# A change to a kernel

A Trainium2 kernel in Tile for eight cores. Each change is traced through the code before it is run; then its result is given, and at the end why.

## The inputs

From the reference program:

~~~python
kernel_name = 'mk_macaron_d1_jaxref_r8_c641a3'
~~~

The reference program's inputs, by name, type and shape, before any split over the cores:

~~~text
L0_attn_x: bfloat16 [4, 1024, 128]
L0_attn_gamma: bfloat16 [128]
L0_attn_w_q: bfloat16 [128, 1024]
L0_attn_w_kv: bfloat16 [128, 2048]
L0_attn_null_kv: bfloat16 [16, 4, 64]
L0_attn_q_scale: bfloat16 [64]
L0_attn_k_scale: bfloat16 [64]
L0_attn_w_out: bfloat16 [1024, 128]
L0_ffn_Wc: bfloat16 [128, 32, 4]
L0_ffn_bc: bfloat16 [32, 4]
L0_ffn_W1: bfloat16 [32, 4, 128, 32]
L0_ffn_b1: bfloat16 [32, 4, 32]
L0_ffn_W2: bfloat16 [32, 4, 128, 32]
L0_ffn_b2: bfloat16 [32, 4, 128]
~~~

## The kernel

This version passes the check below.

~~~python
import contextlib
import math
import ml_dtypes
import numpy as np
import concourse.bass as bass
from concourse import mybir
from concourse.libnrt import PhysicalAddress, get_dma_mask_from_physical, logical_to_physical_core_id
from concourse.kernels.custom_comms.operand import DstId, remote_transfer
from concourse.kernels.custom_comms.subchip_allgather import NODE, plan
from concourse.masks import make_identity
A = mybir.AluOpType
F = mybir.ActivationFunctionType
AX = mybir.AxisListType
BF = mybir.dt.bfloat16
FP = mybir.dt.float32
NPBF = ml_dtypes.bfloat16
HEADS, DH, N, D = 16, 64, 1024, 128
SLOTS, PAIRS = 8, 4
KR = DH + 6
EPS = 1e-5
NEG = -1e30
GROUPS = [list(range(8))]
def input_shard_spec():
    return {
        "L0_attn_x": (("core_a", "core_b"), "hbm", None),
        "L0_ffn_W1": (("core_a", "core_b", "hbm"), None, None, None),
        "L0_ffn_W2": (("core_a", "core_b", "hbm"), None, None, None),
    }
def _slopes():
    start = 2.0 ** (-(2.0 ** (-(math.log2(HEADS) - 3.0))))
    return np.array([start * start**i for i in range(HEADS)], dtype=np.float32).astype(np.float64)
def _split3(v):
    hi = v.astype(NPBF)
    r = v - hi.astype(np.float64)
    mid = r.astype(NPBF)
    lo = (r - mid.astype(np.float64)).astype(NPBF)
    return np.stack([hi, mid, lo], axis=-1)
AUG = PAIRS * 8 * 2 * 2 * 6
C_MASK, C_M16, C_SEL, C_NUL, C_END = AUG, AUG + 128, AUG + 144, AUG + 272, AUG + 278
def _tables():
    sl = _slopes()
    tab = np.zeros((2, 128, C_END), NPBF)
    p = np.arange(128)
    for h in range(2):
        aug = np.ones((128, PAIRS, 8, 2, 2, 6), NPBF)
        for s in range(SLOTS):
            for u in range(8):
                pos = _split3(sl[2 * s + h] * (128.0 * u + p))
                aug[:, s // 2, u, 0, s % 2, 3:6] = pos
                aug[:, s // 2, u, 1, s % 2, 0:3] = -pos
        tab[h, :, :AUG] = aug.reshape(128, AUG)
        tab[h, :, C_MASK:C_M16] = np.where(p[:, None] > p[None, :], NEG, 0.0).astype(NPBF)
        row = np.arange(128)
        tab[h, :, C_M16:C_SEL] = ((row[:, None] // 2) % 16 == np.arange(16)[None]).astype(NPBF)
        for k in range(2):
            for s in range(SLOTS):
                r = k * 8 + s
                tab[h, r, C_SEL:C_NUL] = ((row // 32 == s // 2) & (row // 16 % 2 == s % 2) & (row % 2 == k)).astype(NPBF)
                tab[h, r, C_NUL : C_NUL + 3] = 1.0
                tab[h, r, C_NUL + 3 : C_END] = _split3(np.array(sl[2 * s + h] * (k - 2.0)))
    tie = np.zeros((128, 512), NPBF)
    tie[0] = 1.0
    tie[1:4] = np.tile(_split3(np.linspace(0.0, 1e-6, 32, dtype=np.float32).astype(np.float64)).T, (1, 16))
    oh = np.zeros((128, 32, 64), NPBF)
    oh[np.arange(32), np.arange(32)] = 1.0
    return tab, tie, oh.reshape(128, 2048), np.zeros((64, SLOTS * N), NPBF)
def _pair_exchange(tc, nc, name, out, sends):
    with tc.collective(replica_groups=GROUPS, shared_outs=[out], sems=1, stream=name) as cc:
        (sem,) = cc.sems
        for arm in tc.SwitchCoreId([mybir.EngineType.Pool], n=NODE):
            me = plan(2, arm.node_id_4 & 1)[arm.pa.phys]
            tr = []
            for par, w in enumerate(me.writes):
                pa = PhysicalAddress.from_phys(w.dst)
                src, dst = sends(me.rank, par)
                tr.append(
                    remote_transfer(
                        dst_ids=[DstId(rid=pa.rid, pnc=pa.pnc)],
                        dma_engine_mask=w.engines,
                        remote_sem=sem.sem,
                        src=src,
                        dst=dst,
                    )
                )
            cc.remote_dma_fused(tr)
        cc.wait_inc(sem, 16, acquire=[out])
def _send_to_first(tc, nc, x, obuf):
    with tc.collective(replica_groups=GROUPS, shared_outs=[obuf[:]], sems=1, stream="o") as cc:
        (sem,) = cc.sems
        for arm in tc.SwitchCoreId([mybir.EngineType.Pool], n=NODE):
            rank = arm.logical % 8
            chip = [
                logical_to_physical_core_id(arm.logical - rank + r, arm.node_id_4 & 1, trn_type="TRN2") for r in range(8)
            ]
            assert chip[rank] == arm.pa.phys
            pa = PhysicalAddress.from_phys(chip[0])
            cc.remote_dma_fused(
                [
                    remote_transfer(
                        dst_ids=[DstId(rid=pa.rid, pnc=pa.pnc)],
                        dma_engine_mask=get_dma_mask_from_physical(chip[rank], chip[0]),
                        remote_sem=sem.sem,
                        src=x,
                        dst=obuf[rank].rearrange("(t p) d -> p t d", p=128),
                    )
                ]
            )
            if rank == 0:
                total = sum(get_dma_mask_from_physical(c, chip[0]).bit_count() for c in chip)
                cc.wait_inc(sem, total, acquire=[obuf[:]])
def kernel(tc, ins, outs):
    nc = tc.nc
    tab_np, tie_np, oh_np, zer_np = _tables()
    tab_dr = nc.inline_tensor(tab_np, name="const_tab")
    tie_dr = nc.inline_tensor(tie_np, name="tie_tab")
    oh_dr = nc.inline_tensor(oh_np, name="oh_tab")
    zer_dr = nc.inline_tensor(zer_np, name="zer_tab")
    pid = nc.partition_id()
    half = pid % 2
    with (
        tc.sbuf_pool(name="cst", bufs=1) as cst,
        tc.sbuf_pool(name="wrk", bufs=1) as wrk,
        tc.sbuf_pool(name="rot", bufs=2) as rot,
    ):
        x0 = cst.tile([128, 4, 128], BF, name="x0")
        w1l = cst.tile([128, 512], BF, name="w1l")
        w2l = cst.tile([128, 512], BF, name="w2l")
        xv = ins["L0_attn_x"][0].rearrange("(t p) d -> p t d", p=128)
        nc.sync.dma_start(out=x0[:, 0:2], in_=xv[:, 0:2])
        nc.scalar.dma_start(out=x0[:, 2:4], in_=xv[:, 2:4])
        nc.scalar.dma_start(
            out=w2l[:].rearrange("p (e f) -> p e f", f=32), in_=ins["L0_ffn_W2"].rearrange("e s d f -> d (e s) f")
        )
        nc.sync.dma_start(
            out=w1l[:].rearrange("p (e f) -> p e f", f=32), in_=ins["L0_ffn_W1"].rearrange("e s d f -> d (e s) f")
        )
        nc.scalar.preload_act_table_set("natural_log_exp_and_others")
        order = contextlib.ExitStack()
        order.enter_context(tc.manual_schedule(engines={mybir.EngineType.Pool}))
        ident = cst.tile([128, 128], BF, name="ident")
        make_identity(nc, ident[:])
        wc = cst.tile([128, 128], BF, name="wc")
        nc.sync.dma_start(out=wc[:], in_=ins["L0_ffn_Wc"].rearrange("d e s -> d (e s)"))
        lbc = cst.tile([128, 128], BF, name="lbc")
        nc.vector.memset(lbc[:], 0.0)
        nc.vector.memset(lbc[0:4], 1.0)
        nc.sync.dma_start(out=lbc[0:1], in_=ins["L0_ffn_bc"].rearrange("(o e) s -> o (e s)", o=1))
        tie = cst.tile([128, 512], BF, name="tie")
        nc.scalar.dma_start(out=tie[:], in_=tie_dr[:])
        b1 = cst.tile([128, 128], BF, name="b1")
        nc.vector.memset(b1[:], 0.0)
        nc.sync.dma_start(out=b1[0:32], in_=ins["L0_ffn_b1"].rearrange("e s f -> e (s f)"))
        onehot = cst.tile([128, 2048], BF, name="onehot")
        nc.sync.dma_start(out=onehot[:], in_=oh_dr[:])
        b2 = cst.tile([128, 128], BF, name="b2")
        nc.sync.dma_start(out=b2[:], in_=ins["L0_ffn_b2"].rearrange("e s d -> (e s) d"))
        epst = cst.tile([128, 2], FP, name="epst")
        nc.vector.memset(epst[:, 0:1], EPS)
        nc.vector.memset(epst[:, 1:2], EPS * EPS)
        hb = cst.tile([128, 32, 4, 16], BF, name="hb")
        nc.vector.memset(hb[:], 0.0)
        KA = cst.tile([128, SLOTS, N], BF, name="KA")
        QA = cst.tile([128, SLOTS, N], BF, name="QA")
        w1 = cst.tile([128, 8, 512], BF, name="w1")
        w2 = cst.tile([128, 8, 512], BF, name="w2")
        w2t = cst.tile([128, 512], BF, name="w2t")
        with tc.psum_pool(name="psw", bufs=1) as psw:
            pw = psw.tile([128, 4, 128], BF, name="pw")
            for e in range(4):
                nc.tensor.transpose(pw[:, e, :], w2l[:, e * 128 : (e + 1) * 128], ident[:])
            nc.scalar.copy(w2t[:], pw[:].rearrange("p e d -> p (e d)"))
        with tc.collective(replica_groups=GROUPS, shared_outs=[w1[:], w2[:]], sems=2, stream="w") as cc:
            s1, s2 = cc.sems
            n1 = cc.remote_dma_broadcast_einops(w1[:], w1l[:], remote_sem=s1, repeat="R p f -> S p R f")
            n2 = cc.remote_dma_broadcast_einops(w2[:], w2t[:], remote_sem=s2, repeat="R p f -> S p R f")
            cc.wait_inc(s1, n1, acquire=[w1[:]])
            cc.wait_inc(s2, n2, acquire=[w2[:]])
        w1f = w1[:].rearrange("p r f -> p (r f)")
        w2f = w2[:].rearrange("p r f -> p (r f)")
        def head_cols(ap2):
            return ap2.rearrange("c (s t d) -> c s t d", t=2, d=DH)[:, :, bass.ds(half, 1), :].rearrange("c s o d -> c s (o d)")
        wkq = cst.tile([128, 2, 512], BF, name="wkq")
        wv = cst.tile([128, 512], BF, name="wv")
        for t, src in (
            (wkq[:, 0], ins["L0_attn_w_kv"][:, 0:1024]),
            (wkq[:, 1], ins["L0_attn_w_q"][:, :]),
            (wv[:], ins["L0_attn_w_kv"][:, 1024:2048]),
        ):
            nc.sync.dma_start(out=t.rearrange("c (s d) -> c s d", d=DH), in_=head_cols(src))
        gam = cst.tile([128, 1], BF, name="gam")
        nc.sync.dma_start(out=gam[:], in_=ins["L0_attn_gamma"].rearrange("(d o) -> d o", o=1))
        tab = cst.tile([128, C_END], BF, name="tab")
        nc.sync.dma_start(out=tab[:], in_=tab_dr[bass.ds(half, 1)].rearrange("o p c -> (o p) c"))
        qs = cst.tile([64, 2], BF, name="qs")
        nc.sync.dma_start(out=qs[:, 0:1], in_=ins["L0_attn_q_scale"].rearrange("(d o) -> d o", o=1))
        nc.sync.dma_start(out=qs[:, 1:2], in_=ins["L0_attn_k_scale"].rearrange("(d o) -> d o", o=1))
        nkv = cst.tile([16, 2, DH], BF, name="nkv")
        nv = ins["L0_attn_null_kv"].rearrange("(s t) (k c) d -> k t s (c d)", t=2, c=2)
        for k in range(2):
            nc.sync.dma_start(
                out=nkv[8 * k : 8 * k + 8].rearrange("s c d -> s (c d)"),
                in_=nv[k, bass.ds(half, 1)].rearrange("o s f -> (o s) f"),
            )
        wo = cst.tile([128, PAIRS, 128], BF, name="wo")
        wov = ins["L0_attn_w_out"].rearrange("(p l t d) m -> l t d p m", l=2, t=2, d=DH)
        for l in range(2):
            nc.sync.dma_start(
                out=wo[64 * l : 64 * l + 64],
                in_=wov[l, bass.ds(half, 1)].rearrange("o d p m -> (o d) p m"),
            )
        for t in (KA, QA):
            nc.sync.dma_start(out=t[64:128].rearrange("p s n -> p (s n)"), in_=zer_dr[:])
        def consts():
            nc.gpsimd.tensor_copy(gamf[:], gam[:])
            nc.gpsimd.memset(NK[:], 0.0)
            nc.gpsimd.memset(pn[:], 0.0)
            nc.gpsimd.memset(ones[:], 1.0)
            nc.gpsimd.tensor_copy(
                KQB[:, :, :, DH:KR], tab[:, 0:AUG].rearrange("p (a b) -> p a b", b=6).rearrange("p (q a) b -> p q a b", q=PAIRS)
            )
            nc.gpsimd.memset(vaug[:, :, :, DH : DH + 1], 1.0)
            nc.gpsimd.memset(c8[:], 1.0)
            qsf = cst.tile([64, 2], FP, name="qsf")
            nc.gpsimd.tensor_copy(qsf[:], qs[:])
            nc.gpsimd.tensor_tensor(c8[0:64], qsf[:, 0:1], qsf[:, 1:2], op=A.mult)
            nc.gpsimd.tensor_scalar(c8[0:64], c8[0:64], 8.0, None, op0=A.mult)
            nsq = cst.tile([16, DH], FP, name="nsq")
            nc.gpsimd.tensor_tensor(nsq[:], nkv[:, 0], nkv[:, 0], op=A.mult)
            nss = cst.tile([16, 1], FP, name="nss")
            w = DH // 2
            while w:
                o = nsq[:, 0:w] if w > 1 else nss[:]
                nc.gpsimd.tensor_tensor(o, nsq[:, 0:w], nsq[:, w : 2 * w], op=A.add)
                w //= 2
            nc.gpsimd.tensor_scalar_max(nss[:], nss[:], 1e-24)
            nmh = cst.tile([16, 1], FP, name="nmh")
            nc.gpsimd.memset(nmh[:], -0.5)
            nc.gpsimd.tensor_tensor(nss[:], nss[:], nmh[:], op=A.pow)
            ntok = cst.tile([16, KR], BF, name="ntok")
            nc.gpsimd.tensor_scalar(ntok[:, 0:DH], nkv[:, 0], nss[:, 0:1], None, op0=A.mult)
            nc.gpsimd.tensor_copy(ntok[:, DH:KR], tab[0:16, C_NUL:C_END])
            nvb = cst.tile([16, DH + 1], BF, name="nvb")
            nc.gpsimd.memset(nvb[:], 1.0)
            nc.gpsimd.tensor_copy(nvb[:, 0:DH], nkv[:, 1])
            return ntok, nvb
        def null_consts(ntok, nvb, bankP):
            bk = bankP([128, 16], BF)
            nc.tensor.transpose(bk[0:KR, :], ntok[:], ident[0:16, 0:16])
            nc.vector.tensor_copy(NK[0:KR, :], bk[0:KR, :])
            bk = bankP([128, DH + 1])
            nc.tensor.matmul(bk[:], lhsT=tab[0:16, C_SEL:C_NUL], rhs=nvb[:], start=True, stop=True)
            vb = cst.tile([128, DH + 1], BF, name="vb")
            nc.vector.tensor_copy(vb[:], bk[:])
            nc.gpsimd.tensor_tensor(
                VN[:].rearrange("r l t d -> r (l t) d"),
                vb[:].unsqueeze(1).broadcast_to((128, 16, DH + 1)),
                tab[:, C_M16:C_SEL].unsqueeze(2).broadcast_to((128, 16, DH + 1)),
                op=A.mult,
            )
        KQB = cst.tile([128, PAIRS, 32, KR], BF, name="KQB")
        vaug = cst.tile([128, 8, SLOTS, DH + 1], BF, name="vaug")
        NK = cst.tile([128, 16], BF, name="NK")
        VN = cst.tile([128, 2, 8, DH + 1], BF, name="VN")
        pn = cst.tile([128, PAIRS, 128], BF, name="pn")
        PNT = cst.tile([128, PAIRS, 128], BF, name="PNT")
        c8 = cst.tile([128, 1], FP, name="c8")
        ones = cst.tile([128, 1], BF, name="ones")
        gamf = cst.tile([128, 1], FP, name="gamf")
        def ffn_banks(ps):
            return [
                lambda shape, dt=FP, tag=tag, n=n: ps.tile(shape, dt, tag=tag, name="b" + tag, bufs=n)
                for tag, n in (("A", 2), ("L", 2), ("O", 2), ("P", 2))
            ]
        bankA = bankL = bankO = bankP = None
        def layernorm(x, name, twice):
            st = wrk.tile([128, 4, nc.vector.BN_STATS_DIM], FP, name=name + "st")
            mv = wrk.tile([128, 4, 2], FP, name=name + "mv")
            for t in range(4):
                nc.vector.bn_stats(st[:, t, :], x[:, t, :])
                nc.vector.bn_aggr(mv[:, t, :], st[:, t, :])
            r = wrk.tile([128, 4], FP, name=name + "r")
            if twice:
                nc.scalar.activation(r[:], mv[:, :, 1], F.Ln, scale=1.0 + EPS, bias=epst[:, 1:2])
            else:
                nc.scalar.activation(r[:], mv[:, :, 1], F.Ln, bias=epst[:, 0:1])
            nc.scalar.activation(r[:], r[:], F.Exp, scale=-0.5)
            xh = wrk.tile([128, 4, 128], BF, name=name + "xh")
            for t in range(4):
                nc.vector.tensor_scalar(
                    xh[:, t, :], x[:, t, :], mv[:, t, 0:1], r[:, t : t + 1], op0=A.subtract, op1=A.mult
                )
            return xh
        def transpose4(src, bank):
            for t in range(4):
                nc.tensor.transpose(bank[:, t, :], src[:, t, :], ident[:])
        def ffn(x, out, name):
            xh = layernorm(x, name, False)
            pl = bankA([128, 512])
            nc.tensor.matmul(pl[:], lhsT=lbc[:], rhs=tie[:], start=True, stop=False, skip_group_check=True)
            pt = bankA([128, 4, 128], BF)
            transpose4(xh, pt)
            xT = wrk.tile([128, 4, 128], BF, name=name + "xT")
            nc.vector.tensor_copy(xT[:], pt[:])
            first = []
            def bias1(q, bk):
                nc.tensor.matmul(
                    bk[:].rearrange("p e s n -> p (e s n)"),
                    lhsT=b1[:],
                    rhs=onehot[:, q * 512 : (q + 1) * 512],
                    start=True,
                    stop=False,
                    skip_group_check=True,
                )
                first.append(bk)
            mx = wrk.tile([128, 16], FP, name=name + "mx")
            pmT = wrk.tile([128, 4, 128], BF, name=name + "pmT")
            pm = wrk.tile([128, 4, 128], BF, name=name + "pm")
            for h in range(2):
                c = slice(256 * h, 256 * h + 256)
                nc.tensor.matmul(
                    pl[:, c],
                    lhsT=wc[:],
                    rhs=xT[:, 2 * h : 2 * h + 2].rearrange("p t c -> p (t c)"),
                    start=False,
                    stop=True,
                    skip_group_check=True,
                )
            pp = bankA([128, 4, 128], BF)
            for q in range(2):
                bias1(q, bankL([128, 8, 4, 16]))
            pt2 = wrk.tile([128, 128, 16], BF, name=name + "pt2")
            gk = [(bankO if g % 2 == 0 else bankP)([128, 4, 128]) for g in range(4)]
            for h in range(2):
                c = slice(256 * h, 256 * h + 256)
                g8 = slice(8 * h, 8 * h + 8)
                t2 = slice(2 * h, 2 * h + 2)
                lg = pl[:, c].rearrange("p (n t) -> p n t", t=32)
                nc.vector.tensor_reduce(mx[:, g8], lg, axis=AX.X, op=A.max)
                nc.vector.tensor_tensor(
                    pmT[:, t2].rearrange("p a (g t) -> p (a g) t", t=32),
                    lg,
                    mx[:, g8].unsqueeze(2).broadcast_to((128, 8, 32)),
                    op=A.is_equal,
                )
                for t in range(2):
                    nc.tensor.transpose(pp[:, 2 * h + t, :], pmT[:, 2 * h + t, :], ident[:])
                nc.scalar.copy(pm[:, t2], pp[:, t2])
            for h in range(2):
                for t in range(2 * h, 2 * h + 2):
                    for g in range(4):
                        nc.tensor.matmul(
                            gk[g][:, t, :],
                            lhsT=xh[32 * g : 32 * g + 32, t, :],
                            rhs=pm[32 * g : 32 * g + 32, t, :],
                            start=True,
                            stop=True,
                            tile_position=(32 * g, 0),
                        )
                for g in range(4):
                    eng = nc.vector.tensor_copy if g % 2 == 0 else nc.scalar.copy
                    eng(
                        pt2[:, :, 4 * g + 2 * h : 4 * g + 2 * h + 2].rearrange("d e t -> d t e"),
                        gk[g][:, 2 * h : 2 * h + 2],
                    )
            rps = wrk.tile([128, 16, 128], BF, name=name + "rps")
            for q in range(4):
                if q >= 2:
                    bias1(q, bankA([128, 8, 4, 16]))
                bk = first[q]
                for e in range(8):
                    ee = 8 * q + e
                    nc.tensor.matmul(
                        bk[:, e].rearrange("p s n -> p (s n)"),
                        lhsT=w1f[:, ee * 128 : (ee + 1) * 128],
                        rhs=pt2[:, 4 * ee : 4 * ee + 4, :].rearrange("p s n -> p (s n)"),
                        start=False,
                        stop=(e == 7),
                        skip_group_check=True,
                    )
                for s in range(4):
                    o = hb[32 * s : 32 * s + 32, 8 * q : 8 * q + 8, s, :]
                    i = bk[32 * s : 32 * s + 32, :, s, :]
                    if q % 2 == 0:
                        nc.vector.tensor_scalar_max(o, i, 0.0)
                    else:
                        nc.scalar.activation(o, i, F.Relu)
            for q in range(4):
                b2k = (bankO if q % 2 == 0 else bankP)([128, 8, 4, 16])
                for e in range(8):
                    ee = 8 * q + e
                    nc.tensor.matmul(
                        b2k[:, e].rearrange("p s n -> p (s n)"),
                        lhsT=w2f[:, ee * 128 : (ee + 1) * 128],
                        rhs=hb[:, ee].rearrange("p s n -> p (s n)"),
                        start=True,
                        stop=True,
                    )
                eng = nc.vector.tensor_copy if q % 2 == 0 else nc.scalar.copy
                eng(
                    rps[:, :, 32 * q : 32 * q + 32].rearrange("d n e -> d e n"),
                    b2k[:].rearrange("p e s n -> p (e s) n"),
                )
            rts = wrk.tile([128, 16, 128], BF, name=name + "rts")
            for h in range(4):
                bk = bankL([128, 4, 128], BF)
                for j in range(4):
                    nc.tensor.transpose(bk[:, j, :], rps[:, 4 * h + j, :], ident[:])
                eng = nc.vector.tensor_copy if h % 2 == 0 else nc.scalar.copy
                eng(rts[:, 4 * h : 4 * h + 4, :], bk[:])
            res = bankP([128, 4, 128])
            for t in range(4):
                nc.tensor.matmul(
                    res[:, t, :], lhsT=pmT[:, t, :], rhs=b2[:], start=(t == 0), stop=False, skip_group_check=True
                )
            for t in range(4):
                for g in range(4):
                    nc.tensor.matmul(
                        res[32 * g : 32 * g + 32, t, :],
                        lhsT=pmT[:, t, 32 * g : 32 * g + 32],
                        rhs=rts[:, 4 * g + t, :],
                        start=False,
                        stop=True,
                        tile_position=(0, 32 * g),
                        skip_group_check=True,
                    )
            for t in range(4):
                nc.vector.scalar_tensor_tensor(out[:, t], res[:, t], 0.5, x[:, t], op0=A.mult, op1=A.add)
        x1 = wrk.tile([128, 4, 128], FP, name="x1")
        with tc.psum_pool(name="psf1", bufs=1) as ps:
            bankA, bankL, bankO, bankP = ffn_banks(ps)
            ffn(x0, x1, "f1")
            ntok, nvb = consts()
            order.close()
            xn = layernorm(x1, "at", True)
            pt = bankA([128, 4, 128], BF)
            transpose4(xn, pt)
            xTo = wrk.tile([128, 512], BF, name="xTo")
            nc.vector.tensor_scalar(xTo[:], pt[:].rearrange("p t c -> p (t c)"), gamf[:, 0:1], None, op0=A.mult)
            XT = wrk.tile([128, 2, 512], BF, name="XT")
            _pair_exchange(tc, nc, "x1", XT[:], lambda me, dst: (xTo[:], XT[:, me, :]))
            XTf = XT[:].rearrange("p h c -> p (h c)")
        OT = wrk.tile([128, PAIRS, N], BF, name="OT")
        rl = wrk.tile([128, PAIRS, 2, 2, 4], FP, name="rl")
        part = wrk.tile([128, 2, 4, 128], BF, name="part")
        def out_proj(qb, bk):
            for t in range(4):
                for p in range(PAIRS):
                    c = qb * 512 + t * 128
                    nc.tensor.matmul(
                        bk[:, t, :], lhsT=OT[:, p, c : c + 128], rhs=wo[:, p, :], start=(p == 0), stop=(p == PAIRS - 1)
                    )
            return bk
        def out_part(qb, bk, eng):
            eng(part[:, qb], bk[:])
        xa = wrk.tile([128, 4, 128], FP, name="xa")
        def guarded(ps):
            with tc.For_i(0, PAIRS, 1) as p:
                for t in range(8):
                    On = rot.tile([128, 2, DH], BF, name="gOn")
                    c = slice(t * 128, t * 128 + 128)
                    w = c.stop
                    for l in range(2):
                        s = bass.ds(2 * p + l, 1)
                        S = ps.tile([128, 1024], FP, name="gS")
                        Sn = ps.tile([128, 2], FP, name="gSn")
                        for k in range(0, w, 512):
                            e = min(k + 512, w)
                            nc.tensor.matmul(
                                S[:, k:e], lhsT=QA[:, s, c].rearrange("r o c -> r (o c)"), rhs=KA[:, s, k:e].rearrange("r o c -> r (o c)"), start=True, stop=e < w, skip_group_check=True
                            )
                        nc.tensor.matmul(
                            S[:, c], lhsT=tab[:, C_MASK:C_M16], rhs=ident[:], start=False, stop=True, skip_group_check=True
                        )
                        nc.tensor.matmul(Sn[:], lhsT=QA[:, s, c].rearrange("r o c -> r (o c)"), rhs=NK[:].rearrange("r (k s) -> r k s", s=8)[:, :, s].rearrange("r k o -> r (k o)"), start=True, stop=True)
                        m = rot.tile([128, 2], FP, name="gm")
                        nc.vector.tensor_reduce(m[:, 0:1], S[:, 0:w], axis=AX.X, op=A.max)
                        nc.vector.tensor_reduce(m[:, 1:2], Sn[:], axis=AX.X, op=A.max)
                        nm = rot.tile([128, 1], FP, name="gnm")
                        nc.vector.tensor_reduce(nm[:], m[:], axis=AX.X, op=A.max)
                        nc.vector.tensor_scalar(nm[:], nm[:], -1.0, None, op0=A.mult)
                        P = rot.tile([128, 9, 128], BF, name="gP")
                        nc.gpsimd.memset(P[:, t + 1, :], 0.0)
                        nc.scalar.activation(
                            P[:, 0 : t + 1, :].rearrange("q k j -> q (k j)"), S[:, 0:w], F.Exp, bias=nm[:, 0:1]
                        )
                        j = bass.ds(32 * p + 16 * l + 2 * t, 2)
                        nc.scalar.activation(P[:, t + 1, j], Sn[:], F.Exp, bias=nm[:, 0:1])
                        O = ps.tile([128, DH + 1], FP, name="gO")
                        for k0 in range(0, t + 2, 4):
                            ks = range(k0, min(k0 + 4, t + 2))
                            bt = ps.tile([128, 4, 128], BF, name="gbt")
                            for k in ks:
                                nc.tensor.transpose(bt[:, k - k0, :], P[:, k, :], ident[:])
                            PT = rot.tile([128, 4, 128], BF, name="gPT")
                            nc.scalar.copy(PT[:, 0 : len(ks)], bt[:, 0 : len(ks)])
                            for k in ks:
                                nc.tensor.matmul(
                                    O[:],
                                    lhsT=PT[:, k - k0, :],
                                    rhs=vaug[:, k, s, :].rearrange("k o d -> k (o d)") if k <= t else VN[:, l, t, :],
                                    start=(k == 0),
                                    stop=(k == t + 1),
                                )
                        r = rot.tile([128, 1], FP, name="gr")
                        nc.vector.reciprocal(r[:], O[:, DH : DH + 1])
                        nc.vector.tensor_scalar(On[:, l, :], O[:, 0:DH], r[:, 0:1], None, op0=A.mult)
                    bt = ps.tile([128, 128], BF, name="gbo")
                    nc.tensor.transpose(bt[:], On[:].rearrange("q l d -> q (l d)"), ident[:])
                    nc.vector.tensor_copy(OT[:, bass.ds(p, 1), c].rearrange("r o c -> r (o c)"), bt[:])
            for qb in range(2):
                out_part(qb, out_proj(qb, ps.tile([128, 4, 128], FP, name="gpo")), nc.vector.tensor_copy)
        with tc.psum_pool(name="psa", bufs=1) as ps:
            def bankS():
                return ps.tile([128, 512], FP, tag="S", name="bS", bufs=3)
            def bankO(shape, dt=FP):
                return ps.tile(shape, dt, tag="O", name="bO", bufs=2)
            def bankP(shape, dt=FP):
                return ps.tile(shape, dt, tag="P", name="bP", bufs=3)
            def prep_v(u, bk, eng):
                nc.tensor.matmul(bk[:], lhsT=XTf[:, u * 128 : (u + 1) * 128], rhs=wv[:], start=True, stop=True)
                eng(vaug[:, u, :, 0:DH], bk[:].rearrange("p (s d) -> p s d", d=DH))
            unit = {}
            def proj(p, uu, bk):
                for i in range(2):
                    u = 2 * uu + i
                    nc.tensor.matmul(
                        bk[:, 4 * i : 4 * i + 4, :].rearrange("p a d -> p (a d)"),
                        lhsT=XTf[:, u * 128 : (u + 1) * 128],
                        rhs=wkq[:, :, p * 128 : (p + 1) * 128],
                        start=True,
                        stop=True,
                    )
            def unit_a(p, uu, bk=None):
                if bk is None:
                    bk = bankP([128, 8, DH])
                proj(p, uu, bk)
                sq = rot.tile([128, 8, DH], FP, name="sq", bufs=3)
                nc.scalar.activation(sq[:], bk[:], F.Square)
                unit[p, uu] = (bk, sq)
            def unit_norm(p, uu):
                unit_sum(p, uu)
                unit_rsqrt(p, uu)
            def unit_sum(p, uu):
                bk, sq = unit[p, uu]
                ss = rot.tile([128, 8], FP, name="ss", bufs=4)
                nc.vector.tensor_reduce(ss[:], sq[:], axis=AX.X, op=A.add)
                nc.vector.tensor_scalar_max(ss[:], ss[:], 1e-24)
                unit[p, uu] = (bk, ss)
            def unit_rsqrt(p, uu):
                ss = unit[p, uu][1]
                nc.scalar.activation(ss[:], ss[:], F.Ln)
                nc.scalar.activation(ss[:], ss[:], F.Exp, scale=-0.5)
            def unit_scale(p, uu):
                bk, rr = unit.pop((p, uu))
                nc.vector.tensor_tensor(
                    KQB[:, p, 8 * uu : 8 * uu + 8, 0:DH], bk[:], rr[:].unsqueeze(2).broadcast_to((128, 8, DH)), op=A.mult
                )
            def unit_b(p, uu, bk=None, on_act=False):
                if bk is None:
                    bk = bankP([128, 2, 2, 2, 128], BF)
                for kq in range(2):
                    for l in range(2):
                        for i in range(2):
                            nc.tensor.transpose(
                                bk[0:KR, kq, l, i, :], KQB[:, p, 8 * uu + 4 * i + 2 * kq + l, :], ident[:]
                            )
                c = slice(uu * 256, uu * 256 + 256)
                ko, ki = KA[0:KR, 2 * p : 2 * p + 2, c], bk[0:KR, 0].rearrange("r l i c -> r l (i c)")
                if on_act:
                    nc.scalar.copy(ko, ki)
                else:
                    nc.vector.tensor_copy(ko, ki)
                qo, qi = QA[0:KR, 2 * p : 2 * p + 2, c], bk[0:KR, 1].rearrange("r l i c -> r l (i c)")
                if on_act:
                    nc.scalar.activation(qo, qi, F.Copy, scale=c8[0:KR, 0:1])
                else:
                    nc.vector.tensor_scalar(qo, qi, c8[0:KR, 0:1], None, op0=A.mult)
            def null_a(p, qb):
                bk = bankP([128, 2, 4, 2])
                for l in range(2):
                    s = 2 * p + l
                    for t in range(4):
                        c = qb * 512 + t * 128
                        nc.tensor.matmul(
                            bk[:, l, t, :], lhsT=QA[:, s, c : c + 128], rhs=NK[:, s :: 8], start=True, stop=True
                        )
                nc.scalar.activation(
                    pn[:, p, 32 * p : 32 * p + 32].rearrange("q (l t k) -> q l t k", l=2, k=2)[:, :, 4 * qb : 4 * qb + 4, :],
                    bk[:],
                    F.Exp,
                )
            def null_b(p, qb):
                bt = bankP([128, 128], BF)
                nc.tensor.transpose(bt[:], pn[:, p, :], ident[:])
                nc.vector.tensor_copy(PNT[:, p, :], bt[:])
            steps = [(p, qb, u) for p in range(PAIRS) for qb in range(2) for u in range(4 * qb + 3, -1, -1)]
            live = {}
            def emit_s(i):
                p, qb, u = steps[i]
                q0 = qb * 512
                c0 = max(0, 128 * u - q0)
                w = 512 - c0
                diag = 128 * u >= q0
                Ps = []
                for l in range(2):
                    S = bankS()
                    s = 2 * p + l
                    m = diag and p == 0
                    nc.tensor.matmul(
                        S[:, 0:w],
                        lhsT=KA[:, s, u * 128 : (u + 1) * 128],
                        rhs=QA[:, s, q0 + c0 : q0 + 512],
                        start=True,
                        stop=not m,
                        skip_group_check=True,
                    )
                    if m:
                        nc.tensor.matmul(
                            S[:, 0:128],
                            lhsT=ident[:],
                            rhs=tab[:, C_MASK:C_M16],
                            start=False,
                            stop=True,
                            skip_group_check=True,
                        )
                    P = rot.tile([128, 512], BF, name="P", bufs=8)
                    nc.scalar.activation(P[:, 0:w], S[:, 0:w], F.Exp)
                    if diag and p > 0:
                        nc.gpsimd.affine_select(
                            P[:, 0:128],
                            P[:, 0:128],
                            pattern=[[1, 128]],
                            compare_op=A.is_ge,
                            fill=0.0,
                            base=0,
                            channel_multiplier=-1,
                        )
                    Ps.append(P)
                live[i] = (Ps, c0)
            def emit_pv(i):
                p, qb, u = steps[i]
                Ps, c0 = live.pop(i)
                if u == 4 * qb + 3:
                    O = [bankO([128, 4, DH + 1]) for _ in range(2)]
                    live["O"] = O
                    for l in range(2):
                        nc.tensor.matmul(
                            O[l][:].rearrange("q t d -> q (t d)"),
                            lhsT=PNT[:, p, :],
                            rhs=VN[:, l, 4 * qb : 4 * qb + 4, :].rearrange("r t d -> r (t d)"),
                            start=True,
                            stop=False,
                            skip_group_check=True,
                        )
                O = live["O"]
                for l in range(2):
                    for t in range(c0 // 128, 4):
                        nc.tensor.matmul(
                            O[l][:, t, :],
                            lhsT=Ps[l][:, t * 128 - c0 : t * 128 - c0 + 128],
                            rhs=vaug[:, u, 2 * p + l, :],
                            start=False,
                            stop=(u == 0),
                            skip_group_check=True,
                        )
            def normalise(p, qb):
                O = live["O"]
                On = rot.tile([128, 4, 2, DH], BF, name="On")
                for l in range(2):
                    nc.vector.reciprocal(rl[:, p, qb, l], O[l][:, :, DH])
                    nc.vector.tensor_tensor(
                        On[:, :, l, :],
                        O[l][:, :, 0:DH],
                        rl[:, p, qb, l].unsqueeze(2).broadcast_to((128, 4, DH)),
                        op=A.mult,
                    )
                return On
            def to_ot(p, qb, On):
                bk = bankP([128, 4, 128], BF)
                for t in range(4):
                    nc.tensor.transpose(bk[:, t, :], On[:, t].rearrange("p l d -> p (l d)"), ident[:])
                nc.vector.tensor_copy(OT[:, p, qb * 512 : qb * 512 + 512], bk[:].rearrange("p t c -> p (t c)"))
            extra = {}
            def at(i, f, *a):
                extra.setdefault(i, []).append((f, a))
            def start():
                by = [ps.tile([128, 1024], BF, tag="S", name="bS", bufs=3) for _ in range(2)]
                vk = []
                def v_mm(u):
                    bk = bankO([128, 512])
                    nc.tensor.matmul(bk[:], lhsT=XTf[:, u * 128 : (u + 1) * 128], rhs=wv[:], start=True, stop=True)
                    vk.append(bk)
                def v_out(u):
                    nc.scalar.copy(vaug[:, u, :, 0:DH], vk[u][:].rearrange("p (s d) -> p s d", d=DH))
                E = mybir.EngineType
                with tc.manual_schedule(engines={E.PE, E.Activation, E.DVE}):
                    null_consts(ntok, nvb, bankO)
                    unit_a(0, 0)
                    unit_a(0, 1)
                    unit_a(0, 2)
                    unit_sum(0, 0)
                    unit_rsqrt(0, 0)
                    unit_a(0, 3, bankS()[:].rearrange("p (a d) -> p a d", d=DH))
                    unit_sum(0, 1)
                    unit_rsqrt(0, 1)
                    v_mm(0)
                    v_mm(1)
                    v_out(0)
                    unit_scale(0, 1)
                    unit_scale(0, 0)
                    unit_sum(0, 2)
                    unit_rsqrt(0, 2)
                    view = [b[:].rearrange("p (a b c d) -> p a b c d", a=2, b=2, c=2) for b in by]
                    unit_b(0, 1, view[0], False)
                    unit_b(0, 0, view[1], True)
                    unit_sum(0, 3)
                    unit_scale(0, 2)
                    unit_rsqrt(0, 3)
                    v_out(1)
                    v_mm(2)
                    v_mm(3)
                    null_a(0, 0)
                    emit_s(0)
                    unit_scale(0, 3)
                    unit_b(0, 2)
                    v_out(2)
                    null_b(0, 0)
                    emit_s(1)
                    unit_b(0, 3)
                    v_out(3)
            for u in range(4, 8):
                at(u - 4, lambda u: prep_v(u, bankP([128, 512]), nc.scalar.copy), u)
            at(12 * PAIRS - 12 + 4 + 4, lambda: out_part(0, out_proj(0, bankP([128, 4, 128])), nc.vector.tensor_copy))
            at(1, null_a, 0, 1)
            at(2, null_b, 0, 1)
            for p in range(1, PAIRS):
                b = 12 * (p - 1)
                for uu in range(4):
                    k = b - 2 + 3 * uu if p > 1 else 3 + 2 * uu
                    at(k, unit_a, p, uu)
                    at(k + 2, unit_norm, p, uu)
                    at(k + 3, unit_scale, p, uu)
                    at(b + 4 + 3 * uu if p > 1 else max(k + 4, 4 + 3 * uu), unit_b, p, uu)
                at(b + 10, null_a, p, 0)
                at(b + 11, null_b, p, 0)
                at(b + 14, null_a, p, 1)
                at(b + 15, null_b, p, 1)
            if True:
                start()
                pend = []
                n = len(steps)
                for i in range(n + 3):
                    if i + 2 < n:
                        emit_s(i + 2)
                    for f, a in extra.get(i, []):
                        f(*a)
                    if pend:
                        to_ot(*pend.pop(0))
                    if 2 <= i <= n + 1:
                        emit_pv(i - 2)
                        p, qb, u = steps[i - 2]
                        if u == 0:
                            pend.append((p, qb, normalise(p, qb)))
            tail = contextlib.ExitStack()
            E = mybir.EngineType
            tail.enter_context(tc.manual_schedule(engines={E.DVE, E.PE, E.Activation}))
            ok = wrk.tile([128, 64], BF, name="ok")
            ok1 = wrk.tile([128, 64], FP, name="ok1")
            rlf = rl[:].rearrange("p a b c d -> p (a b c d)")
            nc.vector.tensor_scalar(ok1[:], rlf, 1e-30, None, op0=A.is_ge)
            nc.vector.scalar_tensor_tensor(ok[:], rlf, 1e20, ok1[:], op0=A.is_le, op1=A.mult)
            okb = bankO([1, 64])
            nc.tensor.matmul(okb[:], lhsT=ones[:], rhs=ok[:], start=True, stop=True)
            okf = wrk.tile([1, 1], FP, name="okf")
            nc.vector.tensor_reduce(okf[:], okb[:], axis=AX.X, op=A.add)
            oki = wrk.tile([1, 1], mybir.dt.int32, name="oki")
            nc.vector.tensor_copy(oki[:], okf[:])
            bk1 = out_proj(1, bankP([128, 4, 128]))
            good = nc.values_load(oki[:], min_val=0, max_val=128 * 64)
            out_part(1, bk1, nc.scalar.copy)
            tail.close()
        with tc.If(good < 128 * 64):
            with tc.psum_pool(name="psg", bufs=1) as ps:
                guarded(ps)
        rec = wrk.tile([128, 2, 4, 128], BF, name="rec")
        _pair_exchange(
            tc,
            nc,
            "x2",
            rec[:],
            lambda me, dst: (part[:, dst].rearrange("p t d -> p (t d)"), rec[:, me].rearrange("p t d -> p (t d)")),
        )
        x2 = wrk.tile([128, 4, 128], FP, name="x2")
        nc.vector.tensor_tensor(xa[:], x1[:], part[:, bass.ds(half, 1)].rearrange("p o t d -> p (o t) d"), op=A.add)
        nc.vector.tensor_tensor(
            x2[:], xa[:], rec[:, bass.ds(1 - half, 1)].rearrange("p o t d -> p (o t) d"), op=A.add
        )
        x3 = wrk.tile([128, 4, 128], BF, name="x3")
        with tc.psum_pool(name="psf2", bufs=1) as ps:
            bankA, bankL, bankO, bankP = ffn_banks(ps)
            ffn(x2, x3, "f2")
        obuf = nc.dram_tensor("obuf", [8, 512, 128], BF)
        _send_to_first(tc, nc, x3[:], obuf)
        with tc.If(pid == 0):
            for c in range(4):
                eng = nc.sync if c % 2 == 0 else nc.scalar
                eng.dma_start(
                    out=outs[0][c].rearrange("(a b) d -> a (b d)", a=16),
                    in_=obuf[2 * c : 2 * c + 2].rearrange("r (a b) d -> (r a) (b d)", a=8),
                )
~~~

## The check

Each version is built for the chip and then run in the instruction-level simulator with its race detector on. The run must end, and the outputs must be finite and agree with the reference within bounds. A version can fail by a data race, a semaphore race, a deadlock, NaN or inf, wrong values, a read of memory that it has not written, or a refusal by the build. The simulator fills memory that was never written with NaN and refuses most reads of bytes that still belong to an earlier tile. Tile gives a tile its slot at its first write; tiles of one tag take their slots in the order in which the code first writes them, while other ready work may be reordered; a deadlock over slots is found when the kernel is built.

## Change 1, to the kernel above

~~~diff
--- before.py
+++ after.py
@@ -159,6 +159,10 @@
         nc.vector.memset(epst[:, 1:2], EPS * EPS)
         hb = cst.tile([128, 32, 4, 16], BF, name="hb")
         nc.vector.memset(hb[:], 0.0)
+        blocks = cst.tile([128, 4], FP, name="blocks")
+        nc.vector.memset(blocks[:], 0.0)
+        for s in range(4):
+            nc.vector.memset(blocks[32 * s : 32 * s + 32, s : s + 1], 1.0)
         KA = cst.tile([128, SLOTS, N], BF, name="KA")
         QA = cst.tile([128, SLOTS, N], BF, name="QA")
         w1 = cst.tile([128, 8, 512], BF, name="w1")
@@ -345,27 +349,23 @@
                 for t in range(2):
                     nc.tensor.transpose(pp[:, 2 * h + t, :], pmT[:, 2 * h + t, :], ident[:])
                 nc.scalar.copy(pm[:, t2], pp[:, t2])
-            for h in range(2):
-                for t in range(2 * h, 2 * h + 2):
-                    for g in range(4):
-                        nc.tensor.matmul(
-                            gk[g][:, t, :],
-                            lhsT=xh[32 * g : 32 * g + 32, t, :],
-                            rhs=pm[32 * g : 32 * g + 32, t, :],
-                            start=True,
-                            stop=True,
-                            tile_position=(32 * g, 0),
-                        )
+            for t in range(4):
                 for g in range(4):
-                    eng = nc.vector.tensor_copy if g % 2 == 0 else nc.scalar.copy
-                    eng(
-                        pt2[:, :, 4 * g + 2 * h : 4 * g + 2 * h + 2].rearrange("d e t -> d t e"),
-                        gk[g][:, 2 * h : 2 * h + 2],
-                    )
+                    nc.tensor.matmul(
+                        gk[g][:, t, :],
+                        lhsT=xh[32 * g : 32 * g + 32, t, :],
+                        rhs=pm[32 * g : 32 * g + 32, t, :],
+                        start=True,
+                        stop=True,
+                        tile_position=(32 * g, 0),
+                    )
+            for q in range(2, 4):
+                bias1(q, bankA([128, 8, 4, 16]))
+            for g in range(4):
+                eng = nc.vector.tensor_copy if g % 2 == 0 else nc.scalar.copy
+                eng(pt2[:, :, 4 * g : 4 * g + 4].rearrange("d e t -> d t e"), gk[g][:])
             rps = wrk.tile([128, 16, 128], BF, name=name + "rps")
             for q in range(4):
-                if q >= 2:
-                    bias1(q, bankA([128, 8, 4, 16]))
                 bk = first[q]
                 for e in range(8):
                     ee = 8 * q + e
@@ -377,13 +377,19 @@
                         stop=(e == 7),
                         skip_group_check=True,
                     )
-                for s in range(4):
-                    o = hb[32 * s : 32 * s + 32, 8 * q : 8 * q + 8, s, :]
-                    i = bk[32 * s : 32 * s + 32, :, s, :]
-                    if q % 2 == 0:
-                        nc.vector.tensor_scalar_max(o, i, 0.0)
-                    else:
-                        nc.scalar.activation(o, i, F.Relu)
+                if q % 2 == 0:
+                    nc.vector.scalar_tensor_tensor(
+                        hb[:, 8 * q : 8 * q + 8],
+                        bk[:],
+                        0.0,
+                        blocks[:].unsqueeze(1).unsqueeze(3).broadcast_to((128, 8, 4, 16)),
+                        op0=A.max,
+                        op1=A.mult,
+                    )
+                else:
+                    for s in range(4):
+                        p4 = slice(32 * s, 32 * s + 32)
+                        nc.scalar.activation(hb[p4, 8 * q : 8 * q + 8, s, :], bk[p4, :, s, :], F.Relu)
             for q in range(4):
                 b2k = (bankO if q % 2 == 0 else bankP)([128, 8, 4, 16])
                 for e in range(8):
@@ -423,12 +429,12 @@
                         tile_position=(0, 32 * g),
                         skip_group_check=True,
                     )
-            for t in range(4):
-                nc.vector.scalar_tensor_tensor(out[:, t], res[:, t], 0.5, x[:, t], op0=A.mult, op1=A.add)
+            nc.vector.scalar_tensor_tensor(out[:], res[:], 0.5, x[:], op0=A.mult, op1=A.add)
         x1 = wrk.tile([128, 4, 128], FP, name="x1")
         with tc.psum_pool(name="psf1", bufs=1) as ps:
             bankA, bankL, bankO, bankP = ffn_banks(ps)
-            ffn(x0, x1, "f1")
+            with tc.manual_schedule(engines={mybir.EngineType.PE}):
+                ffn(x0, x1, "f1")
             ntok, nvb = consts()
             order.close()
             xn = layernorm(x1, "at", True)
@@ -798,7 +804,8 @@
         x3 = wrk.tile([128, 4, 128], BF, name="x3")
         with tc.psum_pool(name="psf2", bufs=1) as ps:
             bankA, bankL, bankO, bankP = ffn_banks(ps)
-            ffn(x2, x3, "f2")
+            with tc.manual_schedule(engines={mybir.EngineType.PE}):
+                ffn(x2, x3, "f2")
         obuf = nc.dram_tensor("obuf", [8, 512, 128], BF)
         _send_to_first(tc, nc, x3[:], obuf)
         with tc.If(pid == 0):
~~~

### Trace

1. The diff, hunk by hunk.
   - Constants: a new `cst` tile `blocks` [128, 4] fp32, one zero memset and four quadrant memsets on DVE.
   - Expert input: the `gk` matmuls run for all `t` first. Then come `bias1` for q=2,3 (tag A), then one copy per `g` into `pt2`. The `bias1` call in the q loop is gone.
   - ReLU: for even q, one `scalar_tensor_tensor` writes all of `hb[:, 8q:8q+8]` instead of four quadrant writes. Odd q keeps the ACT writes under a slice name.
   - Output: four `scalar_tensor_tensor` become one over [128, 4, 128].
   - Both `ffn` calls sit in `tc.manual_schedule(engines={PE})`.

2. `blocks`. The zero memset covers 128x4, then `blocks[32 * s : 32 * s + 32, s : s + 1]` gets 1.0. For s=0 that is rows 0-31 column 0; for s=3, rows 96-127 column 3. The starts 0, 32, 64, 96 are quadrant starts and each write is one column wide. The later memsets overlap the first one's bytes on the same engine; these are tracked tile accesses, so Tile orders them as write-after-write. Every byte is written under this name before `ffn` reads it. The tile needs 16 bytes per partition before padding, so no space sum is needed.

3. Tag A with PE in program order: can a slot wait close a cycle? Tag A has two slots.
   - `pl` is first written by the `lbc` matmul: slot 0. `pt` is first written by `transpose4`: slot 1.
   - `pp` needs `pt` released. `pt` is last read by the `xT` copy, which needs only the transposes already issued on PE. The `wc` matmuls that follow use `xT` and `pl`.
   - The q=2 bias tile needs `pl` released. Its last reader is the `is_equal` for h=1, which needs the `wc` matmul for h=1, earlier on PE.
   - The q=3 bias tile needs `pp` released. Its last reader is `nc.scalar.copy(pm[:, t2], pp[:, t2])` at h=1, which needs transposes earlier on PE.

   Both bias matmuls follow the `gk` matmuls, which need `pm` anyway. Each wait points at work whose PE inputs are already issued, so tag A has no cycle.

4. Tags L, O and P under the same order.
   - L: `bias1(0)` and `bias1(1)` take both slots. They are freed by the q=0 DVE op and the q=1 ACT ops. The `rts` banks h=0..3 come after the second layer, which needs all of `hb`.
   - O and P: `gk[0]`, `gk[2]` take O and `gk[1]`, `gk[3]` take P. The `b2k` tiles need them released by the four `pt2` copies. Those need only `gk` matmuls, earlier on PE. `res` is the fifth P tile and needs the q=1 `b2k` released by an ACT copy.

   Eight banks in all, A2+L2+O2+P2, unchanged. First-layer matmuls at q=0 read `pt2` columns from all four `g`; those copies wait on no later PE work. No cycle is found here either.

5. `first` order. It is filled q=0,1 before the h loop and q=2,3 before the q loop, so `bk = first[q]` picks the right bank: first trip `first[0]` on L, middle trip `first[2]` on A, last `first[3]` on A. Each `bias1` has `start=True` over 128 partitions and 512 columns, a whole bank. The PSUM page of the Trainium skill says such a write clears the bits of that whole bank in the quadrants written; every tile here has its own bank, so no other open group is cleared. The eight `start=False` matmuls then accumulate.

6. `gk` and `pt2`. The four row tiles `(32 * g, 0)` write four separate PSUM tiles, so different row tiles do not share a bank. Per bank, `t`=0..3 use `start=True` on disjoint columns and none accumulates later, so cleared bits cost nothing. The old copy put token tile 2h+j of group g at index 4g+2h+j; the new slice `4 * g : 4 * g + 4` puts t at 4g+t. For g=3, t=3 both give 15. Source [128, 4, 128] and the rearranged destination [d, t=4, e=128] agree in shape. All bytes of `gk[g]` exist before its copy, which depends on all four writes.

7. The masked ReLU: shapes, legality and values.
   - `blocks[:].unsqueeze(1).unsqueeze(3)` is [128, 1, 4, 1], broadcast to [128, 8, 4, 16]. `bk` and the `hb` slice are [128, 8, 4, 16] too. Each operand has at most three free dimensions: steps (0, 1, 0) for `blocks`, a contiguous run for the others.
   - `bk` is the only PSUM input, `blocks` is in SBUF, and the output goes to SBUF. The PSUM page allows VectorE one PSUM tensor input; there is exactly one.
   - Could an off-block value be NaN, so that a product with 0 stays NaN? `bias1` and the e=0..7 matmuls cover all 128 rows and 512 columns with finite inputs, so max(x, 0) times 0 is 0.
   - At row 40 (s=1) only index 1 survives, matching the old write `hb[32*s.., s, :]`.

   Odd q still relies on the zero memset of `hb`, whose odd ranges no even-q write touches: q=0 covers experts 0-7, q=2 covers 16-23. Values equal the old ones in f1 and f2.

8. The merged final operation. `out`, `res` and `x` are all [128, 4, 128]: `x0` bf16 to `x1` fp32, then `x2` fp32 to `x3` bf16. `res` is the sole PSUM input. All sixteen accumulating matmuls touch the tile read, so it waits for every one of them. The formula 0.5*res + x is the same for every `t`.

9. Nested manual schedule. At f1 the Pool scope opened by `order` is still open, so a PE scope opens inside it and closes before `order.close()`. Does this put Pool work behind PE or lose its order? `ffn` issues nothing on Pool, and the collective on stream `w` is written before it, so Pool's order does not change in either reading. The first-layer matmuls wait for `w1` through `acquire`; that Pool wait needs `w1l`, `w2t` and peers, none of which depends on `ffn`. Whether the builder accepts nesting is not on the printed lines. Around f2 there is no outer scope.

10. Other removed order. PE no longer fills gaps by reordering, but each manual position was shown to depend on earlier PE work. The `res` group keeps its written order: the t=0 `start=True` matmul runs first in that bank. Semaphore counts and collective calls are unchanged.

11. Weighing. No slot cycle, shared accumulation bank, unwritten read or changed value was found. The riskiest new access is the full-bank `scalar_tensor_tensor` on even q, closed by the `bias1` matmul covering 128x512 and by `blocks` being nonzero only at column s of quadrant s. The remaining doubt is the builder's treatment of the nested scope. The forecast is a pass.

Verdict before the run: it passes the check (chance of passing: 84 in 100).

### Result

The version was refused by the build.

~~~text
AssertionError: scalar_tensor_tensor: in1 lowers to [[4, 128], [0, 8], [1, 4], [0, 16]], which has 3 free dimensions of more than one element; the compiler back end takes at most two besides the partition dimension (contiguous dimensions merge: slice or rearrange the operand so that they do, or issue one scalar_tensor_tensor per outer index) (the compiler back end: "ScalarTensorTensor instruction requires 2D or 3D inputs")
~~~

## Trying a fix

The build refuses `in1` of the even-q `scalar_tensor_tensor`. `blocks` has rows of four elements, so `[4, 128]` is its partition dimension. `unsqueeze(1).unsqueeze(3).broadcast_to((128, 8, 4, 16))` adds `[0, 8]` over experts, `[1, 4]` over blocks and `[0, 16]` over tokens. The steps 0, 1, 0 cannot merge, leaving three free dimensions where two are allowed. Step 7 counted these three and took them as legal. The repair can give the mask a form whose last two dimensions are contiguous. Storing each flag sixteen times gives `[1, 64]` beside `[0, 8]`, and keeps one operation per bank; splitting by expert would need eight. The bank and the `hb` slice flatten likewise. The merged final operation reads and writes whole contiguous tiles, so it has not this slip.

~~~diff
--- before.py
+++ after.py
@@ -160,8 +160,8 @@
         hb = cst.tile([128, 32, 4, 16], BF, name="hb")
         nc.vector.memset(hb[:], 0.0)
-        blocks = cst.tile([128, 4], FP, name="blocks")
+        blocks = cst.tile([128, 64], FP, name="blocks")
         nc.vector.memset(blocks[:], 0.0)
         for s in range(4):
-            nc.vector.memset(blocks[32 * s : 32 * s + 32, s : s + 1], 1.0)
+            nc.vector.memset(blocks[32 * s : 32 * s + 32, 16 * s : 16 * s + 16], 1.0)
         KA = cst.tile([128, SLOTS, N], BF, name="KA")
         QA = cst.tile([128, SLOTS, N], BF, name="QA")
@@ -380,8 +380,8 @@
                 if q % 2 == 0:
                     nc.vector.scalar_tensor_tensor(
-                        hb[:, 8 * q : 8 * q + 8],
-                        bk[:],
+                        hb[:, 8 * q : 8 * q + 8].rearrange("p e s n -> p e (s n)"),
+                        bk[:].rearrange("p e s n -> p e (s n)"),
                         0.0,
-                        blocks[:].unsqueeze(1).unsqueeze(3).broadcast_to((128, 8, 4, 16)),
+                        blocks[:].unsqueeze(1).broadcast_to((128, 8, 64)),
                         op0=A.max,
                         op1=A.mult,
~~~

All three tensor operands become [128, 8, 64], and `in1` lowers to free steps 0 and 1 with counts 8 and 64. Column 16s+n carries the flag of block s, so the values stay those of the intended mask. The tile grows from 16 to 256 bytes per partition, small beside the other constants. The remaining doubt is a second fault hidden by this refusal, chiefly the nested PE schedule; no slot cycle is seen in it. Chance of passing: 88 in 100.

The patched version passed the check.

The pass confirms that the expanded mask builds in both `ffn` calls with outputs within bounds, and that no second fault was hidden, the nested PE scope included. The patch cures the fault for the check and keeps one operation per even-q bank; it takes 240 more bytes per partition before padding. The `rearrange` calls on output and in0 were not tested alone, and the patched version was not run on a chip.

## Why change 1 failed

The rule comes from the message: for `scalar_tensor_tensor` the compiler back end takes at most two dimensions of more than one element besides the partition dimension. Two dimensions merge only when the outer step equals the inner step times the inner count. Before the change, even q used `tensor_scalar_max` on one quadrant and one `s` at a time, with no mask operand, so no broadcast pattern had to be lowered.

On a chip. The build refuses this version, so no program exists and nothing reaches a chip.

The trace in hindsight. Step 7 went wrong. It says "Each operand has at most three free dimensions: steps (0, 1, 0) for `blocks`, a contiguous run for the others". The steps were right and named the offending pattern, but three was taken as acceptable without a limit for `scalar_tensor_tensor`. The printed code shows the three dimensions that cannot merge; the limit of two is known from the message.

Step 11 named this same instruction as the riskiest access but closed it on written bytes and mask values alone, leaving legality aside, and put the remaining doubt on the nested scope. The patched version leaves the nested `manual_schedule` as it was and passed, so the nesting was accepted.

Step 9 also speaks of "that Pool wait" for the `acquire` on `w1`, which is false: by default `cc.wait_inc` only declares the count and runs on no engine, so the matmuls that read `w1` are what wait. Its conclusion that Pool's order does not change still holds. Step 2's coverage argument for the four-column mask was sound.

To carry over. When several elementwise calls are merged into one `scalar_tensor_tensor`, write each operand's lowered steps and counts, a broadcast operand's included, merge only contiguous dimensions whose outer step equals inner step times inner count, and require at most two free dimensions of more than one element to remain.
